# A change to a kernel

A Trainium2 kernel in raw Bass. Each change is traced through the code before it is run; then its result is given, and at the end why.

## The inputs

From the reference program:

~~~python
kernel_name = 'mk_gnn_preln_d4_gnn_r64_e9a030'
~~~

The reference program's inputs, by name, type and shape:

~~~text
x: float32 [100000, 128]
src: int32 [25000]
dst: int32 [25000]
edge_attr_128: float32 [25000, 128]
edge_attr_2: float32 [25000, 2]
L0_gnn_W_gea: float32 [128, 128]
L0_gnn_W_lin: float32 [128, 128]
L0_gnn_gamma: float32 [128]
L0_gnn_beta: float32 [128]
L1_gnn_W_lin: float32 [128, 128]
L1_gnn_att: float32 [4, 32]
L1_gnn_W_eb: float32 [4, 1]
L1_gnn_bias: float32 [128]
L1_gnn_W_res: float32 [128, 128]
L2_gnn_W: float32 [128, 384]
L3_gnn_W_l: float32 [128, 128]
L3_gnn_W_r: float32 [128, 128]
L3_gnn_b_l: float32 [128]
~~~

## The kernel

This version passes the check below. Parts that the changes do not touch are left out, as marked.

~~~python
import concourse.bass as bass
from concourse import mybir
from contextlib import ExitStack, contextmanager
f32 = mybir.dt.float32
bf16 = mybir.dt.bfloat16
i32 = mybir.dt.int32
ALU = mybir.AluOpType
ACT = mybir.ActivationFunctionType
AX = mybir.AxisListType
P = 125
J = 8
B = P * J
C = 128
# ... lines 14 to 22 left out
START = 64
FIRST = 16
# ... lines 25 to 41 left out
        self.by = {c: sum(p[3] == c for p in self.part) for c in "DA"}
        self.adders = sum(u.adds for u in units)
# ... lines 44 to 64 left out
def gnn_program(nc, x, src_pt, dst_pt, run_last, run_last_before, run_end_before, dst_next_pt, src_row, dst_row, dst_prev_row,
                edge_attr, edge_attr2_pt, w_gea, w_lin0, w_lin0_t, gamma, beta, w_lin1, att, w_eb, bias1, w_res1,
                w_self2, w_fwd2, w_bwd2, w_l3, w_r3, b_l3, out):
    N, E = x.shape[0], edge_attr.shape[0]
    NB, EIT, T = N // B, E // B, E // P
    assert NB * B == N and EIT * B == E and NB == 4 * EIT
    CW = C + 1
    PE_, DV, AC, GP, SP_ = nc.tensor, nc.vector, nc.scalar, nc.gpsimd, nc.sync
    def dram(name, shape, dt=f32):
        return nc.dram_tensor(name, shape, dt, kind="Internal").ap()
    slot_of = dram("slot_of", [N, 1], i32)
# ... lines 76 to 80 left out
    proj1 = dram("proj1", [2 * E, C])
# ... lines 82 to 84 left out
    fwd2 = dram("fwd2", [2 * E, C])
# ... lines 86 to 89 left out
    proj3 = dram("proj3", [2 * E, C])
# ... lines 91 to 101 left out
        sem = nc.alloc_semaphore(name)
# ... lines 103 to 105 left out
    used, fresh, primed = [], [], []
    def sem_of(ctx, name):
        return ctx.enter_context(cleared_semaphore(name))
    def dma_sem(ctx, name):
        sem = sem_of(ctx, name)
        fresh.remove(sem)
        primed.append(sem)
        return sem
    def prime(pool):
        for sem in primed:
# ... lines 116 to 120 left out
        for n, sem in enumerate(fresh):
# ... lines 122 to 124 left out
    def clear_semaphores():
        nc.clear_and_free_semaphores(used)
# ... lines 127 to 141 left out
    src_i = keep("src_i", [P, T], i32)
    dst_i = keep("dst_i", [P, T], i32)
# ... lines 144 to 148 left out
    lead_i = keep("lead_i", [P, T], i32)
    again = keep("again", [P, T])
    once_i = keep("once_i", [P, T], i32)
    slot_e = keep("slot_e", [P, T], i32)
    slot_v = keep("slot_v", [P, T], i32)
    reduced = keep("reduced", [P, T])
    slot_s = keep("slot_s", [P, T], i32)
    slot_d = keep("slot_d", [P, T], i32)
# ... lines 157 to 160 left out
    with ExitStack() as ctx:
        def tile(name, shape, dt=f32):
            return ctx.enter_context(nc.sbuf_tensor(name, shape, dt))
        nxt = tile("nxt", [P, T], i32)
        firsts, last = tile("firsts", [P, T], i32), tile("last", [P, EIT], i32)
# ... lines 166 to 177 left out
        after, after_col = tile("after", [1, EIT + 1]), tile("after_col", [EIT, 1])
        g_bank, a_bank, d_bank = (ctx.enter_context(nc.psum_tensor("c_" + n, [128, 512], f32)) for n in ("g", "a", "d"))
        loaded = sem_of(ctx, "c_loaded")
        dve = sem_of(ctx, "c_dve_step")
        idn = sem_of(ctx, "c_ident")
        moved = sem_of(ctx, "c_bias_moved")
        zset = sem_of(ctx, "c_zero_set")
        parted, kept = sem_of(ctx, "c_boundaries_found"), sem_of(ctx, "c_boundaries_stored")
        cleared, scanned, turned = sem_of(ctx, "c_next_cleared"), sem_of(ctx, "c_scanned"), sem_of(ctx, "c_turned")
# ... lines 187 to 213 left out
        def _(pool):
            GP.memset(ident[:, :], 0.0).then_inc(idn, 1)
# ... lines 216 to 218 left out
            GP.memset(later_tile[:, :], 1.0).then_inc(idn, 1)
# ... lines 220 to 222 left out
            GP.iota(slot_v[:, :], [[P, T]], base=E, channel_multiplier=1).then_inc(idn, 1)
            GP.iota(slot_e[:, :], [[P, T]], base=0, channel_multiplier=1).then_inc(idn, 1)
# ... lines 225 to 240 left out
        def _(v):
# ... lines 242 to 294 left out
            step(DV.tensor_copy(slot_d.rearrange("p (i j) -> p j i", j=J),
# ... lines 296 to 304 left out
        def _(a):
            a.wait_ge(zset, START + 1)
            for name in ("l1", "l3"):
# ... lines 308 to 314 stand in the diff
            for back, _, _, what in steps:
                if 0 <= n - back < count:
                    what(eng, n - back)
# ... lines 318 to 323 stand in the diff
                    what(eng, i - back if back else i)
        for n in range(end, count + last):
            peeled(n)
    class Stage:
        def __init__(self, ctx, tag, units, when=None, period=None, gram_bank=None, banks=4):
# ... lines 329 to 332 left out
            self.period = period or len(units)
# ... lines 334 to 336 left out
            s = lambda n: sem_of(ctx, f"{tag}_{n}")
# ... lines 338 to 357 left out
        def stats(self, v, i, k):
# ... lines 359 to 362 left out
            v.wait_ge(self.s_norm, i * (2 * n) + (2 * b + 2 - back * 2 * n + START))
            if self.u[k].ready:
                self.u[k].ready(v, i)
            for j in range(J):
                last = DV.bn_stats(st[:, j, :], x[:, j, :])
            last.then_inc(self.s_step, 1)
# ... lines 369 to 382 left out
        def coef(self, v, i, k):
            sm, n, u = self.sm[k % NST], self.plan.n, self.u[k]
            if u.known:
                b, back = self.plan.user(k, NST)
                v.wait_ge(self.s_norm, i * (2 * n) + (2 * b + 2 - back * 2 * n + START))
# ... lines 388 to 401 left out
        def norm(self, a, i, k):
# ... lines 403 to 406 left out
            if self.u[b].adds:
                a.wait_ge(self.s_xh, i * pl.adders + (pl.added(b) - back * pl.adders + START))
            scale, shift = self.factors(k)
            for j in range(J):
                ins = AC.activation(h[:, j, 0:C], self.u[k].x[:, j, :], ACT.Relu, scale=scale[:, j:j + 1],
                                    bias=shift[:, j:j + 1])
                if j % HALF == HALF - 1:
                    ins.then_inc(self.s_norm, 1)
        def turn(self, pe, i, k):
            pl, u, h = self.plan, self.u[k], self.h[k % NH]
            for half in range(2):
                pe.wait_ge(self.s_norm, START + i * (2 * pl.n) + 2 * k + half + 1)
# ... lines 419 to 456 left out
        def part(self, eng, i, k, half, q):
            n = self.plan.index(k, half, q)
            eng.wait_ge(self.s_mm, START + i * self.plan.parts + n + 1)
            return self.mm[n % self.banks][0:P, :].rearrange("p (j c) -> p j c", c=C)
        def vector(self, ends={}, at={}):
            steps = []
# ... lines 463 to 469 left out
        def scalar(self, ends={}, at={}):
            steps = []
# ... lines 472 to 479 left out
        def tensor(self, at={}):
            steps = []
# ... lines 482 to 491 left out
    class Tick:
# ... lines 493 to 511 left out
        def place(self, stage, at, before=None, back=1):
# ... lines 513 to 516 left out
        def end(self, v, i, layer):
# ... lines 518 to 524 left out
            if layer == 0:
                v.wait_ge(s.s_norm, START + i * (2 * s.plan.n) + 2 * k + 2)
                DV.tensor_tensor(xl[1][:, :, :], self.x0[:, :, :], s.h[k % NH][:, :, 0:C], ALU.add).then_inc(s.s_xh, 1)
                v.wait_ge(s.s_xh, START + i * s.plan.adders + s.plan.added(k))
# ... lines 529 to 540 left out
        def load(self, sp, i):
            s = self.stage
            wait_sp(sp, s.s_xh, i * s.plan.adders + (s.plan.added(self.k[0]) - s.plan.adders + START))
# ... lines 544 to 550 left out
        def moves(self, at={}):
            s = self.stage
            steps = [(s.when[self.k[0]] + 3 - s.period, 0, self.load)]
            last = at.get("store", (s.when[self.k[3]] + 3, 0))
            return steps + ([(*last, self.store)] if self.s_stored is not None else [])
    def wait_sw(pool, sem, value):
        pool.wait_ge(sem, value)
        pool.sem_inc(pool_passed, 1)
# ... lines 559 to 561 left out
    def gather(to, table, index):
        return GP.indirect_dma_start(out=to, out_offset=None, in_=table,
                                     in_offset=bass.IndirectOffsetOnAxis(ap=index, axis=0))
    def scatter(table, index, of, limit):
        return GP.indirect_dma_start(out=table, out_offset=bass.IndirectOffsetOnAxis(ap=index, axis=0), in_=of,
                                     in_offset=None, bounds_check=limit, oob_is_err=False)
# ... lines 568 to 573 left out
    class Chain:
        def __init__(self, sem, steps):
            self.sem, self.steps, self.n, self.i, self.eng = sem, steps, 0, None, None
        def start(self, eng, i):
            assert self.n in (0, self.steps), self.n
            self.eng, self.i, self.n = eng, i, 0
            return self.step
        def step(self, ins):
            self.n += 1
            assert self.n <= self.steps
            ins.then_inc(self.sem, 1)
# ... lines 585 to 591 stand in the diff
            self.V, self.width, self.drow, self.s_row = V, width, drow, s_row
            self.carry_bank, self.banks = carry_bank, banks
            per = 512 // width
# ... lines 595 to 597 left out
            s = lambda n: sem_of(ctx, f"{tag}_run_{n}")
            self.S, self.ends = t("S", [rows, J, P]), t("ends", [P, J * R])
            self.on, self.kept, self.total = t("on", [R, R]), t("kept", [R, width]), t("total", [P, J, width])
            if drow is not None:
                self.d8 = t("d8", [P + 1, J], i32)
            self.s_eq, self.s_step = s("equalities_ready"), s("step")
            self.s_carry, self.s_kept, self.s_sum, self.s_total = s("carry_in_psum"), s("carry_kept"), s("sum_in_psum"), s("sum_kept")
# ... lines 605 to 608 left out
        def load(self, sp, i):
            wait_sp(sp, self.s_sum, START + i * self.n)
# ... lines 611 to 618 left out
        def equalities(self, v, i):
            step = self.ch.start(v, i)
            v.wait_ge(self.s_sum, START + i * self.n)
# ... lines 622 to 627 left out
        def carry(self, pe, i):
            pe.wait_ge(self.s_eq, START + i + 1)
            pe.wait_ge(self.s_kept, START + i)
# ... lines 631 to 634 left out
        def keep_carry(self, a, i):
            a.wait_ge(self.s_carry, START + i + 1)
            self.moved(a, i)
            AC.activation(self.kept[:, :], self.carry_bank[0:R, :], ACT.Copy).then_inc(self.s_kept, 1)
        def move_carry(self, sp, i):
            wait_sp(sp, self.s_sum, START + i * self.n)
            wait_sp(sp, self.s_kept, START + i + 1)
            sp.dma_start(self.V[P:P + 1, :, :], self.kept[0:J, :]).then_inc(self.s_tail, 16)
        def moved(self, eng, i):
            eng.wait_ge(self.s_tail, START + i * 16)
# ... lines 645 to 647 left out
        def sums(self, *gs):
            def do(pe, i):
# ... lines 650 to 653 left out
                for g in gs:
# ... lines 655 to 659 left out
                    ins.then_inc(self.s_sum, 1)
            return do
        def keep_sums(self, *gs):
            def do(a, i):
                for g in gs:
                    a.wait_ge(self.s_sum, i * self.n + (g + 1 + START))
# ... lines 666 to 668 left out
        def used(self, eng, i):
            eng.wait_ge(self.s_sum, START + i * self.n)
        def ready(self, eng, i, g=None):
            g = self.n - 1 if g is None else g
            eng.wait_ge(self.s_total, i * self.n + (g + 1 + START))
    with ExitStack() as ctx:
        tile = lambda n, s, d=f32: ctx.enter_context(nc.sbuf_tensor("A_" + n, s, d))
        xu, xv = tile("xu", [P, J, C]), tile("xv", [P, J, C])
# ... lines 677 to 679 left out
        s_u, s_v = dma_sem(ctx, "A_src_rows"), dma_sem(ctx, "A_dst_rows")
        s_xg = [sem_of(ctx, f"A_x_block{n}") for n in range(4)]
        uU = Unit("U", xu, [("lin0", None, "A"), ("gea", None, "D")], adds=True,
                  ready=lambda v, i: v.wait_ge(s_u, FIRST + i * (16 * J) + 16 * J))
        uV = Unit("V", xv, [("lin0", None, "A")], adds=True,
                  ready=lambda v, i: v.wait_ge(s_v, FIRST + i * (16 * J) + 16 * J))
# ... lines 686 to 689 left out
        kU, kV, kG = 0, 2, (1, 3, 4, 5)
        st = Stage(ctx, "A", [uU, grams[0], uV, *grams[1:]], gram_bank=gram_bank, banks=3)
        pl = st.plan
# ... lines 693 to 697 left out
        drow, srow = tile("drow", [P + 1, B], i32), tile("srow", [P, B], i32)
# ... lines 699 to 703 left out
        hh = tile("hh", [P, J, C])
        none = tile("none", [P, 2 * CW])
# ... lines 706 to 713 stand in the diff
        counting = Chain(sem_of(ctx, "A_counting_step"), 2)
        s_once, s_cnt = sem_of(ctx, "A_once_ready"), sem_of(ctx, "A_later_counted")
        s_eqst = sem_of(ctx, "A_equalities_stored")
        s_last = sem_of(ctx, "A_last_slots_moved")
        runs = Runs(ctx, "A", V_all, 2 * C, s_dr, c_bank[:, 0:2 * C], [t_bank], drow=drow, stored=s_eqst)
        s_ag, s_both, s_crd = sem_of(ctx, "A_conv_ready"), sem_of(ctx, "A_conv_plus_y_ready"), sem_of(ctx, "A_corrections_read")
# ... lines 720 to 727 stand in the diff
        block = ctx.enter_context(nc.Block())
        @block.gpsimd
        def _(pool):
            GP.memset(upper[:, :], 1.0).then_inc(s_upper, 1)
            pool.wait_ge(s_upper, START + 1)
# ... lines 733 to 767 stand in the diff
            sp.dma_start(last_slot_row[:, :], slot_d[P - 1:P, :]).then_inc(s_last, 16)
            share = back.rearrange("(p r) c -> p (r c)", p=P)
# ... lines 770 to 781 left out
            def load_targets(sp, i):
                wait_sp(sp, runs.s_eq, START + i)
                sp.dma_start(drow[:, :], bcast_row(dst_row, i, P + 1)).then_inc(s_dr, 16)
# ... lines 785 to 787 left out
            def load_block(n):
                def do(sp, i):
                    wait_sp(sp, st.s_norm, i * (2 * pl.n) + (2 * kG[n] + 2 - 2 * pl.n + START))
# ... lines 791 to 793 left out
            def store_sum(k, n):
                def do(sp, i):
                    wait_sp(sp, st.s_xh, START + i * 2 + n)
                    split_load(sp, own(a0[k], i), a0b[k], s_sta[k])
                return do
            def store_y(sp, i):
                wait_sp(sp, st.s_done["A"], i * pl.by["A"] + pl.taken("A", kU))
# ... lines 801 to 819 left out
        def _(v):
# ... lines 821 to 825 left out
            for n in range(NH):
                last = DV.memset(st.h[n][:, :, C:CW], 1.0)
            last.then_inc(s_set, 1)
            v.wait_ge(s_upper, START + 2)
            def repeats(v, i):
# ... lines 831 to 841 left out
                DV.scalar_tensor_tensor(out=once_i[:, bass.ds(i * J, J)], in0=again[:, bass.ds(i * J, J)],
                                        scalar=float(N), in1=s8[:, :], op0=ALU.mult, op1=ALU.add).then_inc(s_once, 1)
            def add_h(v, i, k, to, x_, s_stored):
                v.wait_ge(s_stored, START + i * 32)
                v.wait_ge(st.s_norm, START + i * (2 * pl.n) + 2 * k + 2)
                DV.tensor_tensor(to[:, :, :], x_[:, :, :], st.h[k % NH][:, :, 0:C], ALU.add).then_inc(st.s_xh, 1)
# ... lines 848 to 871 left out
            def finish(v, i):
# ... lines 873 to 876 left out
                v.wait_ge(st.s_done["A"], i * pl.by["A"] + pl.taken("A", kV))
# ... lines 878 to 889 left out
        def _(a):
            a.wait_ge(s_set, START + 1)
# ... lines 892 to 895 left out
            def take_u(a, i):
                a.wait_ge(s_sty["S"], START + i * 32)
# ... lines 898 to 902 left out
            def keep_sums(g):
                def do(a, i):
                    if g == 0:
                        a.wait_ge(s_ag, START + i)
                    a.wait_ge(runs.s_sum, i * runs.n + (g + 1 + START))
# ... lines 908 to 916 left out
        def _(pe):
            pe.wait_ge(s_set, START + 1)
            PE_.matmul(gram_bank[:, 0:2 * CW], none[:, 0:C], none[:, :], start=True, stop=False)
            def carry(pe, i):
                pe.wait_ge(st.s_done["D"], i * pl.by["D"] + pl.taken("D", kU, 1, 1))
# ... lines 922 to 932 left out
    with ExitStack() as ctx:
# ... lines 934 to 941 left out
        step_ = sem_of(ctx, "N_dve_step")
        s_mm, s_std, s_moved = sem_of(ctx, "N_matmul"), sem_of(ctx, "N_std"), sem_of(ctx, "N_bias_moved")
        s_full = sem_of(ctx, "N_scaled")
        s_piece = sem_of(ctx, "N_pieces")
# ... lines 946 to 1004 left out
    with ExitStack() as ctx:
        tile = lambda n, s, d=f32: ctx.enter_context(nc.sbuf_tensor("W_" + n, s, d))
        x0, final = tile("x0", [P, J, C]), tile("final", [P, J, C])
        s_x0 = sem_of(ctx, "W_x_block")
        tick = Tick(x0, final, s_x0, None, 0)
        st = Stage(ctx, "W", tick.units, period=5)
# ... lines 1011 to 1017 left out
        def _(v):
            pipeline(v, st.period, st.vector(tick.ends()), 3)
        @block.scalar
        def _(a):
            pipeline(a, st.period, st.scalar(), 3)
        @block.tensor
        def _(pe):
            pipeline(pe, st.period, st.tensor(), 3)
    with ExitStack() as ctx:
        tile = lambda n, s, d=f32: ctx.enter_context(nc.sbuf_tensor("B_" + n, s, d))
        sem = lambda n: sem_of(ctx, "B_" + n)
        x0, final = tile("x0", [P, J, C]), tile("final", [P, J, C])
        s_x0, s_fin = sem("x_block"), sem("out_stored")
        a0b = {k: tile("a0" + k, [P, J, C]) for k in "DS"}
        yb = {k: tile("y0" + k, [P, J, C]) for k in "DS"}
        pj = {k: tile("proj" + k, [P, J, C]) for k in "DS"}
# ... lines 1034 to 1048 stand in the diff
        uS = Unit("S1", a0b["S"], [("lin1", None, "A"), ("sum1", bias3["l1"], "D")],
                  ready=lambda v, i: v.wait_ge(s_x1["S"], START + i + 1))
        uT = Unit("S2", x2s, [("self2", None, "A"), ("fwd2", None, "A"), ("bwd2", None, "A")],
                  ready=lambda v, i: v.wait_ge(st.s_done["D"], i * pl.by["D"] + pl.taken("D", kS, 1, 1)))
        t3, t2, t1, t0 = tick.units
        st = Stage(ctx, "B", [uS, t3, t2, t1, uT, t0, uD])
        kS, kT, kD = 0, 4, 6
        tick.place(st, (1, 2, 3, 5))
        pl = st.plan
        start_semaphores()
        block = ctx.enter_context(nc.Block())
        @block.gpsimd
        def _(pool):
# ... lines 1062 to 1084 stand in the diff
            def load(k, unit):
                def do(sp, i):
                    wait_sp(sp, st.s_done["D"], i * pl.by["D"] + pl.taken("D", unit, 1, 1, back=1))
# ... lines 1088 to 1090 left out
            def store(k, unit):
                def do(sp, i):
                    wait_sp(sp, st.s_done["A"], i * pl.by["A"] + pl.taken("A", unit))
                    split_load(sp, rows(proj1, i, E if k == "S" else 0), pj[k], s_pst[k])
                    wait_sp(sp, st.s_done["D"], i * pl.by["D"] + pl.taken("D", unit, 1, 1))
                    if k == "S":
                        split_load(sp, own(x2t["S"], i), x2s, s_xst)
# ... lines 1098 to 1111 left out
        def _(v):
# ... lines 1113 to 1123 left out
            def end(k, unit, to, s_stored):
# ... lines 1125 to 1154 left out
    with ExitStack() as ctx:
        tile = lambda n, s, d=f32: ctx.enter_context(nc.sbuf_tensor("C_" + n, s, d))
        sem = lambda n: sem_of(ctx, "C_" + n)
# ... lines 1158 to 1160 left out
        pu, pv = tile("pu", [P, J, C]), tile("pv", [P, J, C])
# ... lines 1162 to 1174 left out
        JH = J * H
        arg, ex = tile("arg", [P, 3 * JH + H]), tile("ex", [P, 3 * JH + H])
# ... lines 1177 to 1189 stand in the diff
        s_arg, s_ex, s_V = sem("exponents_ready"), sem("exp_ready"), sem("values_ready")
        s_x2 = sem("x2_ready")
        runs = Runs(ctx, "C", V_all, CH, s_dr, r_bank[:, 64:64 + CH], [t_bank])
        s_xst, s_2st = sem("stored_x2"), [sem(f"stored_part2{n}") for n in range(3)]
        tick = Tick(x0, final, s_x0, s_fin, 3 + EIT)
        uD = Unit("D2", x2b, [("self2", None, "A"), ("fwd2", None, "A"), ("bwd2", None, "A")],
                  ready=lambda v, i: v.wait_ge(s_x2, START + i + 1))
        st = Stage(ctx, "C", tick.units + [uD], period=6, when=[0, 1, 2, 3, 5], banks=3)
        kD = 4
        tick.place(st, range(4))
        pl = st.plan
# ... lines 1201 to 1205 left out
            return pv_kept[:, bass.ds((i % 2) * J, J), :]
        @block.gpsimd
# ... lines 1208 to 1238 stand in the diff
            sp.dma_start(eb_b[:, :], w_eb.to_broadcast([P, H])).then_inc(s_con2, 16)
            def load_boundaries(sp, i):
                wait_sp(sp, s_G, START + i)
# ... lines 1242 to 1248 left out
            def store_parts(sp, i):
                for q, to in enumerate((own(self2["D"], i), rows(fwd2, i), rows(bwd2, i))):
                    wait_sp(sp, st.s_done["A"], i * pl.by["A"] + pl.taken("A", kD, 1, q))
                    split_load(sp, to, part2[q], s_2st[q])
            pipeline(sp, st.period, tick.moves() + [(3 - 6, 2.5, runs.load), (-7, 1, load_boundaries), (-1, 1.5, load_res), (4, 4.5, store_x2),
# ... lines 1254 to 1257 left out
        def _(v):
# ... lines 1259 to 1261 left out
            DV.memset(f_last[:, :], -FAR).then_inc(s_set, 1)
            v.wait_ge(s_set, START + 1)
# ... lines 1264 to 1270 left out
            def logits(v, i):
                step = ch["logits"].start(v, i)
                v.wait_ge(s_ls, START + i + 1)
                v.wait_ge(s_pu, FIRST + i * (16 * J) + 16 * J)
# ... lines 1275 to 1282 left out
            def self_logits(v, i):
                step = ch["self"].start(v, i)
                v.wait_ge(s_kept, START + i + 1)
# ... lines 1286 to 1312 left out
            def values(v, i):
# ... lines 1314 to 1320 left out
                DV.tensor_tensor(before, before, f.unsqueeze(2).to_broadcast([R, H, HC]), ALU.mult).then_inc(s_V, 1)
            def finish(v, i):
# ... lines 1323 to 1336 left out
                v.wait_ge(st.s_norm, i * (2 * pl.n) + (2 * kD + 2 - 2 * pl.n + START))
# ... lines 1338 to 1342 left out
        def _(a):
            def keep_pv(a, i):
                a.wait_ge(s_pv, FIRST + i * (16 * J) + 16 * J)
                a.wait_ge(s_x2, i + (START - 1))
                AC.activation(kept_rows(i), pv[:, :, :], ACT.Copy).then_inc(s_kept, 1)
# ... lines 1348 to 1371 left out
        def _(pe):
            pe.wait_ge(s_set, START + 1)
# ... lines 1374 to 1387 left out
            def carry(pe, i):
                pe.wait_ge(s_V, START + i + 1)
# ... lines 1390 to 1394 left out
    with ExitStack() as ctx:
        tile = lambda n, s, d=f32: ctx.enter_context(nc.sbuf_tensor("D_" + n, s, d))
        sem = lambda n: sem_of(ctx, "D_" + n)
# ... lines 1398 to 1400 left out
        fu_all, bv = tile("fu", [P + 1, J, CW]), tile("bv", [P, J, CW])
        fu = fu_all[0:P]
# ... lines 1403 to 1405 left out
        Dt, r_all = tile("Dt", [P + 2, J, CW]), tile("r_all", [T // 2, 2, CW])
        not_last, l8 = tile("not_last", [P, 1]), tile("l8", [P, J])
# ... lines 1408 to 1420 stand in the diff
        s_freed = sem("adds_passed")
        s_fu, s_rg, s_add = (dma_sem(ctx, "D_" + n) for n in ("src_rows", "last_rows", "back_added"))
        s_dr, s_sr, s_sl, s_eq = sem("dst_row"), sem("src_row"), sem("self_loaded"), sem("equalities_ready")
        s_B, s_Bs = sem("back_in_psum"), sem("back_kept")
        runs = Runs(ctx, "D", fu_all, CW, s_dr, b_bank[0][:, 2 * CW:3 * CW], [t_bank], rows=P + 2)
        s_idx, s_sum, s_sst = sem("back_index_step"), sem("self_plus_mean"), sem("stored_self")
        ticks = [Tick(x0[k], final[k], s_x0[k], s_fin[k], 3 + 2 * EIT + k, 2, f"_{k}") for k in range(2)]
        st = Stage(ctx, "D", ticks[0].units + ticks[1].units, when=[0, 1, 2, 3, 5, 6, 7, 8], period=10, banks=2)
        ticks[0].place(st, range(4), ticks[1], 1)
        ticks[1].place(st, range(4, 8), ticks[0], 0)
        pl = st.plan
# ... lines 1432 to 1435 left out
        def _(pool):
            prime(pool)
# ... lines 1438 to 1469 stand in the diff
            def load_indices(sp, i):
                wait_sp(sp, s_eq, START + i)
                sp.dma_start(srow[:, :], bcast_row(src_row, i, P)).then_inc(s_sr, 16)
            def load_rows(sp, i):
                wait_sp(sp, s_bvm, START + i * len(GROUPS))
                runs.load(sp, i)
                sp.dma_start(runs.S[P + 1:P + 2].rearrange("p j q -> p (j q)"),
# ... lines 1477 to 1481 left out
            def load_self(sp, i):
                wait_sp(sp, s_sum, START + i)
                split_load(sp, selfb, own(self2["D"], i), s_sl)
            def store_sum(sp, i):
                wait_sp(sp, s_sum, START + i + 1)
# ... lines 1487 to 1493 left out
        def _(v):
# ... lines 1495 to 1498 left out
            DV.memset(r_all[:, :, :], 1.0).then_inc(s_set, 1)
            v.wait_ge(s_set, START + 1)
# ... lines 1501 to 1503 left out
            DV.tensor_tensor(by_pair(apart), pads[:, :].unsqueeze(1).to_broadcast([P, T // 2, 2]), by_pair(slot_s),
                             ALU.subtract).then_inc(s_idx, 1)
            v.wait_ge(s_idx, START + 1)
            DV.tensor_tensor(moved_on[:, :], apart[:, :], again[:, :], ALU.mult).then_inc(s_idx, 1)
            v.wait_ge(s_idx, START + 2)
            DV.tensor_tensor(idx[:, :], moved_on[:, :], slot_s[:, :], ALU.add).then_inc(s_set, 1)
            def same_source(v, i):
# ... lines 1511 to 1523 left out
                DV.tensor_tensor(firsts(idx), hit[:, :], firsts(slot_s), ALU.add).then_inc(s_ixr, 1)
# ... lines 1525 to 1531 left out
            def finish(v, i):
# ... lines 1533 to 1540 left out
                DV.tensor_tensor(sumb[:, :, :], meanb[:, :, :], selfb[:, :, :], ALU.add).then_inc(s_sum, 1)
# ... lines 1542 to 1544 left out
        def _(a):
            def keep_first(a, i):
                a.wait_ge(s_sum, START + i)
# ... lines 1548 to 1564 left out
            a.wait_ge(s_rg, FIRST + 32)
# ... lines 1566 to 1570 left out
        def _(pe):
            pe.wait_ge(s_set, START + 1)
            def carry(pe, i):
                pe.wait_ge(s_fu, FIRST + i * (16 * J) + 16 * J)
                pe.wait_ge(s_Bs, i * len(GROUPS) + (1 - len(GROUPS) + START))
                runs.carry(pe, i)
            def targets(pe, i):
                pe.wait_ge(s_masked, START + i + 1)
                pe.wait_ge(s_dr, START + i * 32 + 32)
# ... lines 1580 to 1598 left out
            pipeline(pe, st.period, st.tensor() + [(2, -1, carry), (2, 2, runs.sums(0)), (4, -1, runs.sums(1)),
                                                   (4, 0.5, runs.sums(2)), (3, -0.5, targets), (6, -0.5, backs)])
    with ExitStack() as ctx:
        tile = lambda n, s, d=f32: ctx.enter_context(nc.sbuf_tensor("E_" + n, s, d))
        sem = lambda n: sem_of(ctx, "E_" + n)
# ... lines 1604 to 1607 left out
        x4b = {k: tile("x4" + k, [P, J, C]) for k in "DS"}
        pj = {k: tile("proj" + k, [P, J, C]) for k in "DS"}
        rc8 = {k: tile("rc8" + k, [P, J]) for k in "DS"}
        s_in = {k: sem("loaded_" + k) for k in "DS"}
        s_x3 = {k: sem("x3_ready_" + k) for k in "DS"}
# ... lines 1613 to 1620 stand in the diff
        kk = {"D": 0, "S": 1}
        pl = st.plan
        ch = {k: Chain(sem("dve_step_" + k), 4) for k in "DS"}
        start_semaphores()
        block = ctx.enter_context(nc.Block())
        @block.gpsimd
        def _(pool):
# ... lines 1628 to 1640 stand in the diff
            def load(k, base):
                def do(sp, i):
                    wait_sp(sp, s_x3[k], START + i)
# ... lines 1644 to 1647 left out
            def store(k, base):
                def do(sp, i):
                    wait_sp(sp, st.s_done["A"], i * pl.by["A"] + pl.taken("A", kk[k]))
                    split_load(sp, rows(proj3, i, base), pj[k], s_pst[k])
                    wait_sp(sp, st.s_done["D"], i * pl.by["D"] + pl.taken("D", kk[k], 1, 1))
                    if k == "D":
                        split_load(sp, own(x4[k], i), x4b[k], s_xst)
# ... lines 1655 to 1660 left out
        def _(v):
            def start(k):
                def do(v, i):
# ... lines 1664 to 1671 left out
                    v.wait_ge(st.s_norm, i * (2 * pl.n) + (2 * n + 2 - 2 * pl.n + START))
# ... lines 1673 to 1676 left out
            def end(k):
                def do(v, i):
# ... lines 1679 to 1681 left out
                    else:
                        v.wait_ge(s_out, FIRST + i * (16 * J))
# ... lines 1684 to 1688 left out
            DV.tensor_tensor(far[:, :], slot_s[:, :], slot_v[:, :], ALU.not_equal).then_inc(s_idx, 1)
            v.wait_ge(s_idx, START + 1)
            DV.scalar_tensor_tensor(out=outs[:, :], in0=far[:, :], scalar=float(N), in1=src_i[:, :],
                                    op0=ALU.mult, op1=ALU.add).then_inc(s_idx, 1)
            pipeline(v, st.period, st.vector({0: end("D"), 1: end("S")}) + [(-1, 3, start("D")), (1, 3, start("S"))])
        @block.scalar
        def _(a):
# ... lines 1696 to 1700 left out
            pipeline(a, st.period, st.scalar({0: proj("D"), 1: proj("S")}))
        @block.tensor
        def _(pe):
            pipeline(pe, st.period, st.tensor())
    with ExitStack() as ctx:
        tile = lambda n, s, d=f32: ctx.enter_context(nc.sbuf_tensor("F_" + n, s, d))
        sem = lambda n: sem_of(ctx, "F_" + n)
# ... lines 1708 to 1720 stand in the diff
        start_semaphores()
        block = ctx.enter_context(nc.Block())
        @block.gpsimd
        def _(pool):
# ... lines 1725 to 1744 stand in the diff
            def load_x4(sp, i):
                wait_sp(sp, s_res, START + i)
                split_load(sp, x4d, own(x4["D"], i), s_ld)
            pipeline(sp, 1, [(-1, 1, runs.load), (0, 0, load_x4), (0, 0.5, runs.move_carry)])
        @block.vector
        def _(v):
            runs.clear()
            DV.memset(pu[:, :, C:CW], 1.0).then_inc(s_set, 1)
            v.wait_ge(s_set, START + 1)
            def finish(v, i):
# ... lines 1755 to 1760 left out
                v.wait_ge(s_ld, START + i * 32 + 32)
                v.wait_ge(s_out, FIRST + i * (16 * J))
                DV.tensor_tensor(outb[:, :, :], meanb[:, :, :], x4d[:, :, :], ALU.add).then_inc(s_res, 1)
# ... lines 1764 to 1772 left out
        def _(pe):
            pe.wait_ge(s_set, START + 1)
            def add_up(pe, i):
                pe.wait_ge(s_pu, FIRST + i * (16 * J) + 16 * J)
# ... lines 1777 to 1801 left out
    before = np.concatenate([none, ends[:-1, J - 1]])[None, :]
# ... lines 1803 to 1821 left out
~~~

## The check

Each version is built for the chip and then run in the instruction-level simulator with its race detector on. The run must end, and the outputs must be finite and agree with the reference within bounds. A version can fail by a data race, a semaphore race, a deadlock, NaN or inf, wrong values, a read of memory that it has not written, or a refusal by the build. The simulator fills memory that was never written with NaN and refuses most reads of bytes that still belong to an earlier tile. The race detector takes semaphore waits and drains, with what follows from them, as order. Queue order serves between TensorE's matmuls and transposes, except in the row-tile case below; on another engine it does not order a compute instruction's write after an earlier compute instruction's read, whatever the distance. It also counts as data races, when nothing orders them, two engines on one PSUM bank and 32-partition quadrant, reads included; two matmuls from different row tiles of one tiling mode into one bank and quadrant; and two Pool instructions in which different Q7 cores both read or both write the same 16 partitions, the cores being counted from each operand's start partition. A wait on an engine's compute instruction covers its earlier compute instructions. Most reads of SBUF or PSUM bytes last written under another tensor's name are refused, padding included.

## Change 1, to the kernel above

~~~diff
--- before.py
+++ after.py
@@ -308,7 +308,7 @@
                 for q in range(3):
                     a.dma_start(bias3[name][q:q + 1, :], piece[name][:, q, :]).then_inc(moved, 16)
             a.wait_ge(moved, START + 16 * 6)
-    def pipeline(eng, period, steps, count=EIT, tail=0):
+    def pipeline(eng, period, steps, count=EIT, tail=0, unroll=False):
         steps = sorted(((s // period, s % period, r, what) for s, r, what in steps), key=lambda t: t[1:3])
         first, last = min(t[0] for t in steps), max(t[0] for t in steps)
         def peeled(n):
@@ -318,6 +318,8 @@
         for n in range(first, last):
             peeled(n)
         end = max(last, count + first - tail)
+        if unroll:
+            end = last
         if end > last:
             with eng.Fori(last, end) as i:
                 for back, _, _, what in steps:
@@ -585,7 +587,10 @@
             self.eng.wait_ge(self.sem, self.i * self.steps + (self.n + START))
         def passed(self, eng, i):
             eng.wait_ge(self.sem, i * self.steps + (self.steps + START))
-    NAMED = 6
+    NAMED = 4
+    NAME_AFTER = (3, 7)
+    def column(t, i, j):
+        return t[:, i * J + j:i * J + j + 1]
     class Runs:
         def __init__(self, ctx, tag, V, width, s_row, carry_bank, banks, drow=None, stored=None, rows=P + 1):
             self.stored = stored
@@ -706,8 +711,6 @@
         zero = tile("zero", [P, J * CW])
         s8, l8 = tile("s8", [P, J], i32), tile("l8", [P, J])
         later = tile("later", [P, J])
-        src8, dst8 = tile("src8", [P, J], i32), tile("dst8", [P, J], i32)
-        once8, slot8 = tile("once8", [P, NAMED], i32), tile("slot8", [P, NAMED], i32)
         s_upper, s_set = sem_of(ctx, "A_upper_set"), sem_of(ctx, "A_constants_set")
         s_gl, s_dr, s_sr = sem_of(ctx, "A_gate_loaded"), sem_of(ctx, "A_dst_row"), sem_of(ctx, "A_src_row")
         s_gate = sem_of(ctx, "A_gate_ready")
@@ -720,8 +723,7 @@
         division = [Chain(sem_of(ctx, f"A_division_step{n}"), 2) for n in range(2)]
         s_sta = {k: sem_of(ctx, "A_stored_x_plus_h_" + k) for k in "DS"}
         s_sty = {k: sem_of(ctx, "A_stored_y_" + k) for k in "DS"}
-        s_cols2 = sem_of(ctx, "A_target_columns")
-        s_cols, s_map = sem_of(ctx, "A_source_columns"), dma_sem(ctx, "A_slot_named")
+        s_map = dma_sem(ctx, "A_slot_named")
         s_gram = sem_of(ctx, "A_gram_done")
         s_zset, s_zero = sem_of(ctx, "A_zeros_set"), sem_of(ctx, "A_back_cleared")
         start_semaphores()
@@ -733,35 +735,27 @@
             GP.affine_select(out=upper[:, :], in_=upper[:, :], compare_op=ALU.is_gt, fill=0.0, base=0,
                              pattern=[[1, P]], channel_multiplier=-1).then_inc(s_upper, 1)
             prime(pool)
-            NAME_AFTER = (2, 5, 7)
             def name_slot(pool, i, n):
                 wait_sw(pool, s_map, FIRST + i * (16 * NAMED) + 16 * n)
-                scatter(slot_of[:, :], once8[:, n:n + 1], slot8[:, n:n + 1], N - 1).then_inc(s_map, 16)
+                scatter(slot_of[:, :], column(once_i, i, n), column(slot_v, i, n), N - 1).then_inc(s_map, 16)
             def fetch_sources(pool, i):
-                pool.wait_ge(s_u, FIRST + i * (16 * J))
-                GP.tensor_copy(src8[:, :], src_i[:, bass.ds(i * J, J)]).then_inc(s_cols, 1)
                 pool.wait_ge(s_once, START + i + 1)
-                pool.wait_ge(s_map, FIRST + i * (16 * NAMED))
-                GP.tensor_copy(once8[:, :], once_i[:, bass.ds(i * J, NAMED)]).then_inc(s_cols, 1)
-                GP.tensor_copy(slot8[:, :], slot_v[:, bass.ds(i * J, NAMED)]).then_inc(s_cols, 1)
-                wait_sw(pool, s_cols, START + i * 3 + 3)
-                wait_sw(pool, st.s_norm, i * (2 * pl.n) + (2 * kU + 2 - 2 * pl.n + START))
-                wait_sw(pool, st.s_xh, i * pl.adders + (START - 1))
+                if i > 0:
+                    pool.wait_ge(st.s_norm, i * (2 * pl.n) + (2 * kU + 2 - 2 * pl.n + START))
+                    pool.wait_ge(st.s_xh, i * pl.adders + (START - 1))
                 for j in range(J):
-                    gather(xu[:, j, :], x[:, :], src8[:, j:j + 1]).then_inc(s_u, 16)
+                    gather(xu[:, j, :], x[:, :], column(src_i, i, j)).then_inc(s_u, 16)
                     if j in NAME_AFTER:
                         name_slot(pool, i, NAME_AFTER.index(j))
             def fetch_targets(pool, i):
-                pool.wait_ge(s_v, FIRST + i * (16 * J))
-                GP.tensor_copy(dst8[:, :], dst_i[:, bass.ds(i * J, J)]).then_inc(s_cols2, 1)
-                wait_sw(pool, s_cols2, START + i + 1)
-                wait_sw(pool, st.s_norm, i * (2 * pl.n) + (2 * kV + 2 - 2 * pl.n + START))
-                wait_sw(pool, st.s_xh, START + i * pl.adders)
+                if i > 0:
+                    pool.wait_ge(st.s_norm, i * (2 * pl.n) + (2 * kV + 2 - 2 * pl.n + START))
+                    wait_sw(pool, st.s_xh, START + i * pl.adders)
                 for j in range(J):
-                    gather(xv[:, j, :], x[:, :], dst8[:, j:j + 1]).then_inc(s_v, 16)
+                    gather(xv[:, j, :], x[:, :], column(dst_i, i, j)).then_inc(s_v, 16)
                     if j in NAME_AFTER:
                         name_slot(pool, i, NAMED // 2 + NAME_AFTER.index(j))
-            pipeline(pool, 1, [(0, 0, fetch_sources), (0, 1, fetch_targets)])
+            pipeline(pool, 1, [(0, 0, fetch_sources), (0, 1, fetch_targets)], unroll=True)
             pool.wait_ge(s_map, FIRST + 16 * NAMED * EIT)
         @block.sync
         def _(sp):
@@ -1034,15 +1028,13 @@
         res = tile("res", [P, J, C])
         x2s = tile("x2s", [P, J, C])
         part2 = [tile(f"part2{n}", [P, J, C]) for n in range(3)]
-        lead8, slot8 = tile("lead8", [P, J], i32), tile("slot8", [P, J], i32)
         s_in = {k: sem("loaded_" + k) for k in "DS"}
         s_x1 = {k: sem("x1_ready_" + k) for k in "DS"}
         bn_step = {k: Chain(sem("bn_step_" + k), 2) for k in "DS"}
         s_pst = {k: sem("stored_proj_" + k) for k in "DS"}
         s_rst, s_xst = sem("stored_res"), sem("stored_x2")
         s_2st = [sem(f"stored_part2{n}") for n in range(3)]
-        s_cols, s_map = sem("source_columns"), dma_sem(ctx, "B_source_named")
-        s_lcols, s_lmap = sem("lead_columns"), dma_sem(ctx, "B_lead_named")
+        s_map, s_lmap = dma_sem(ctx, "B_source_named"), dma_sem(ctx, "B_lead_named")
         tick = Tick(x0, final, s_x0, s_fin, 3)
         uD = Unit("D1", a0b["D"], [("lin1", None, "A"), ("res1", bias3["l1"], "D")],
                   ready=lambda v, i: v.wait_ge(s_x1["D"], START + i + 1))
@@ -1062,23 +1054,15 @@
             prime(pool)
             LATE = J - NAMED
             def name_sources(pool, i):
-                pool.wait_ge(s_map, FIRST + i * (16 * LATE))
-                GP.tensor_copy(lead8[:, 0:LATE], once_i[:, bass.ds(i * J + NAMED, LATE)]).then_inc(s_cols, 1)
-                GP.tensor_copy(slot8[:, 0:LATE], slot_v[:, bass.ds(i * J + NAMED, LATE)]).then_inc(s_cols, 1)
-                wait_sw(pool, s_cols, START + i * 2 + 2)
                 for n in range(LATE):
                     wait_sw(pool, s_map, FIRST + i * (16 * LATE) + 16 * n)
-                    scatter(slot_of[:, :], lead8[:, n:n + 1], slot8[:, n:n + 1], N - 1).then_inc(s_map, 16)
-            pipeline(pool, 1, [(0, 0, name_sources)])
+                    scatter(slot_of[:, :], column(once_i, i, NAMED + n), column(slot_v, i, NAMED + n), N - 1).then_inc(s_map, 16)
+            pipeline(pool, 1, [(0, 0, name_sources)], unroll=True)
             pool.wait_ge(s_map, FIRST + 16 * LATE * EIT)
             def name_leads(pool, i):
-                pool.wait_ge(s_lmap, FIRST + i * (16 * J))
-                GP.tensor_copy(lead8[:, :], lead_i[:, bass.ds(i * J, J)]).then_inc(s_lcols, 1)
-                GP.tensor_copy(slot8[:, :], slot_e[:, bass.ds(i * J, J)]).then_inc(s_lcols, 1)
-                wait_sw(pool, s_lcols, START + i * 2 + 2)
                 for j in range(J):
-                    scatter(slot_of[:, :], lead8[:, j:j + 1], slot8[:, j:j + 1], N - 1).then_inc(s_lmap, 16)
-            pipeline(pool, 1, [(0, 0, name_leads)])
+                    scatter(slot_of[:, :], column(lead_i, i, j), column(slot_e, i, j), N - 1).then_inc(s_lmap, 16)
+            pipeline(pool, 1, [(0, 0, name_leads)], unroll=True)
             pool.wait_ge(s_lmap, FIRST + 16 * T)
         @block.sync
         def _(sp):
@@ -1177,13 +1161,10 @@
         den, gd, ed = (tile(n, [P, J, H]) for n in ("den", "gd", "ed"))
         resb, x2b = tile("resb", [P, J, C]), tile("x2b", [P, J, C])
         part2 = [tile(f"part2{n}", [P, J, C]) for n in range(3)]
-        src8, pu8 = tile("src8", [P, J], i32), tile("pu8", [P, J], i32)
-        ss8, sd8 = tile("ss8", [P, J], i32), tile("sd8", [P, J], i32)
         t_bank, r_bank = psum("T"), psum("R")
         l_bank = psum("L")
         s_con, s_con2, s_set = sem("att_loaded"), sem("eb_loaded"), sem("constants_set")
         s_pu, s_pv, s_slots = (dma_sem(ctx, "C_" + n) for n in ("src_rows", "dst_rows", "slots_fetched"))
-        s_cols, s_src, s_tgt = sem("slots_copied"), sem("sources_copied"), sem("targets_copied")
         s_dr, s_rl = sem("equalities_loaded"), sem("res_loaded")
         s_lg, s_ls, s_kept = sem("logits_ready"), sem("self_logits_ready"), sem("pv_kept")
         s_lT, s_lgT, s_G, s_R = sem("logits_turned"), sem("logits_row_ready"), sem("maximum_ready"), sem("maximum_turned")
@@ -1208,31 +1189,20 @@
         def _(pool):
             prime(pool)
             def target_rows(pool, i):
-                pool.wait_ge(s_pv, FIRST + i * (16 * J))
-                GP.tensor_copy(sd8[:, :], slot_d[:, bass.ds(i * J, J)]).then_inc(s_tgt, 1)
-                pool.wait_ge(s_kept, START + i)
-                wait_sw(pool, s_tgt, START + i + 1)
+                if i > 0:
+                    wait_sw(pool, s_kept, START + i)
                 for j in range(J):
-                    gather(pv[:, j, :], proj1[:, :], sd8[:, j:j + 1]).then_inc(s_pv, 16)
-            def take_slots(pool, i):
-                pool.wait_ge(s_slots, FIRST + i * (16 * J) + 16 * J)
-                wait_sw(pool, s_pu, FIRST + i * (16 * J))
-                GP.tensor_copy(pu8[:, :], ss8[:, :]).then_inc(s_cols, 1)
-                GP.tensor_copy(slot_s[:, bass.ds(i * J, J)], ss8[:, :]).then_inc(s_cols, 1)
+                    gather(pv[:, j, :], proj1[:, :], column(slot_d, i, j)).then_inc(s_pv, 16)
             def find_slots(pool, i):
-                pool.wait_ge(s_slots, FIRST + i * (16 * J))
-                GP.tensor_copy(src8[:, :], src_i[:, bass.ds(i * J, J)]).then_inc(s_src, 1)
-                pool.wait_ge(s_cols, START + i * 2)
-                wait_sw(pool, s_src, START + i + 1)
                 for j in range(J):
-                    gather(ss8[:, j:j + 1], slot_of[:, :], src8[:, j:j + 1]).then_inc(s_slots, 16)
+                    gather(column(slot_s, i, j), slot_of[:, :], column(src_i, i, j)).then_inc(s_slots, 16)
             def source_rows(pool, i):
-                pool.wait_ge(s_cols, START + i * 2 + 2)
-                wait_sw(pool, s_V, START + i)
+                if i > 0:
+                    pool.wait_ge(s_V, START + i)
+                wait_sw(pool, s_slots, FIRST + i * (16 * J) + 16 * J)
                 for j in range(J):
-                    gather(pu[:, j, :], proj1[:, :], pu8[:, j:j + 1]).then_inc(s_pu, 16)
-            pipeline(pool, 1, [(0, 0, target_rows), (0, 0.1, take_slots), (-1, 0.2, find_slots), (0, 0.3, source_rows)])
-            pool.wait_ge(s_cols, START + 2 * EIT)
+                    gather(pu[:, j, :], proj1[:, :], column(slot_s, i, j)).then_inc(s_pu, 16)
+            pipeline(pool, 1, [(0, 0, target_rows), (-1, 0.2, find_slots), (0, 0.3, source_rows)], unroll=True)
         @block.sync
         def _(sp):
             sp.dma_start(att_b[:, :], att.to_broadcast([P, C])).then_inc(s_con, 16)
@@ -1408,13 +1378,10 @@
         srow = tile("srow", [P, B], i32)
         s8, rc8 = tile("s8", [P, J], i32), tile("rc8", [P, J])
         idx, apart = tile("idx", [P, T], i32), tile("apart", [P, T])
-        idx8 = tile("idx8", [P, J], i32)
-        from8 = tile("from8", [P, J], i32)
         selfb, meanb, sumb = tile("selfb", [P, J, C]), tile("meanb", [P, J, C]), tile("sumb", [P, J, C])
         GROUPS = [range(0, 2), range(2, 5), range(5, 8)]
         t_bank, b_bank = psum("T"), [psum(f"B{n}") for n in range(len(GROUPS))]
         s_set = sem("constants_set")
-        s_from, s_ix = sem("sources_copied"), sem("index_copied")
         s_bv, s_Dt, s_rr, s_lr = sem("targets_kept"), sem("target_rows_loaded"), sem("last_rows_stored"), sem("last_equalities")
         s_bvm, s_masked = sem("targets_in_psum"), sem("target_rows_masked")
         s_ixr = sem("index_ready")
@@ -1438,32 +1405,27 @@
             pool.wait_ge(s_set, START + 2)
             def sources(p):
                 def do(pool, i):
-                    if p == 0:
-                        pool.wait_ge(s_fu, FIRST + i * (16 * J))
-                        GP.tensor_copy(from8[:, :], slot_s[:, bass.ds(i * J, J)]).then_inc(s_from, 1)
-                        wait_sw(pool, s_from, START + i + 1)
+                    if p == 0 and i > 0:
                         wait_sw(pool, runs.s_sum, START + i * runs.n)
                     for j in (2 * p, 2 * p + 1):
-                        gather(fu[:, j, 0:C], fwd2[:, :], from8[:, j:j + 1]).then_inc(s_fu, 16)
+                        gather(fu[:, j, 0:C], fwd2[:, :], column(slot_s, i, j)).then_inc(s_fu, 16)
                 return do
             for h in range(2):
                 gather(r_all[:, h, 0:C], bwd2[:, :], last_slots[:, h:h + 1]).then_inc(s_rg, 16)
             def add_back(m):
                 def do(pool, i):
                     if m == 0:
-                        pool.wait_ge(s_add, FIRST + i * (16 * J))
                         wait_sw(pool, s_ixr, START + i + 1)
-                        GP.tensor_copy(idx8[:, :], idx[:, bass.ds(i * J, J)]).then_inc(s_ix, 1)
-                        wait_sw(pool, s_ix, START + i + 1)
                     wait_sw(pool, s_Bs, i * len(GROUPS) + ((2 * m + 2) // 3 + 1 + START))
                     pool.wait_ge(s_add, i * (16 * J) + (32 * m + FIRST))
                     pool.sem_inc(s_freed, 1)
                     for n in (2 * m, 2 * m + 1):
                         GP.indirect_dma_start(out=back[:, :], in_=bs[:, n, :], in_offset=None, compute_op=ALU.add,
-                                              out_offset=bass.IndirectOffsetOnAxis(ap=idx8[:, n:n + 1], axis=0))\
+                                              out_offset=bass.IndirectOffsetOnAxis(ap=column(idx, i, n), axis=0))\
                             .then_inc(s_add, 16)
                 return do
-            pipeline(pool, 4, [(p, 0, sources(p)) for p in range(4)] + [(4 + m, 1, add_back(m)) for m in range(J // 2)])
+            pipeline(pool, 4, [(p, 0, sources(p)) for p in range(4)] + [(4 + m, 1, add_back(m)) for m in range(J // 2)],
+                     unroll=True)
             pool.wait_ge(s_add, FIRST + 16 * T)
         @block.sync
         def _(sp):
@@ -1613,8 +1575,7 @@
         s_pst = {k: sem("stored_proj_" + k) for k in "DS"}
         s_xst = sem("stored_x4_D")
         outs, far = tile("outs", [P, T], i32), tile("far", [P, T])
-        put8 = tile("put8", [P, J], i32)
-        s_idx, s_put, s_out = sem("places_ready"), sem("places_copied"), dma_sem(ctx, "E_rows_written")
+        s_idx, s_out = sem("places_ready"), dma_sem(ctx, "E_rows_written")
         units = [Unit(k + "3", x3b[k], [("l3", None, "A"), ("r3", bias3["l3"], "D")],
                       ready=lambda v, i, k=k: v.wait_ge(s_x3[k], START + i + 1)) for k in "DS"]
         st = Stage(ctx, "E", units, when=[0, 2], period=4)
@@ -1628,13 +1589,10 @@
             prime(pool)
             pool.wait_ge(s_idx, START + 2)
             def put(pool, i):
-                pool.wait_ge(s_out, FIRST + i * (16 * J))
-                GP.tensor_copy(put8[:, :], outs[:, bass.ds(i * J, J)]).then_inc(s_put, 1)
-                wait_sw(pool, s_put, START + i + 1)
                 wait_sw(pool, st.s_done["D"], i * pl.by["D"] + pl.taken("D", kk["S"], 1, 1))
                 for j in range(J):
-                    scatter(out[:, :], put8[:, j:j + 1], x4b["S"][:, j, :], N - 1).then_inc(s_out, 16)
-            pipeline(pool, 1, [(0, 0, put)])
+                    scatter(out[:, :], column(outs, i, j), x4b["S"][:, j, :], N - 1).then_inc(s_out, 16)
+            pipeline(pool, 1, [(0, 0, put)], unroll=True)
             pool.wait_ge(s_out, FIRST + 16 * T)
         @block.sync
         def _(sp):
@@ -1708,13 +1666,11 @@
         pu_all = tile("pu", [P + 1, J, CW])
         pu = pu_all[0:P]
         rc8 = tile("rc8", [P, J])
-        from8, lead8 = (tile(n, [P, J], i32) for n in ("from8", "lead8"))
         x4d, meanb, outb = (tile(n, [P, J, C]) for n in ("x4d", "meanb", "outb"))
         t_banks = [ctx.enter_context(nc.psum_tensor(f"F_T{n}", [128, 512], f32)) for n in range(3)]
         c_bank = ctx.enter_context(nc.psum_tensor("F_carry", [128, 512], f32))
         s_pu, s_out = dma_sem(ctx, "F_src_rows"), dma_sem(ctx, "F_rows_written")
-        s_set, s_from, s_lead, s_dr, s_ld = (sem(n) for n in (
-            "constants_set", "slots_copied", "leads_copied", "dst_row", "x4_D_loaded"))
+        s_set, s_dr, s_ld = (sem(n) for n in ("constants_set", "dst_row", "x4_D_loaded"))
         s_res = sem("rows_ready")
         runs = Runs(ctx, "F", pu_all, CW, s_dr, c_bank[:, 0:CW], t_banks)
         ch = {n: Chain(sem("step_" + n), c) for n, c in (("finish", 3),)}
@@ -1725,20 +1681,15 @@
             prime(pool)
             pool.wait_ge(s_set, START + 1)
             def fetch(pool, i):
-                runs.used(pool, i)
-                pool.wait_ge(s_pu, FIRST + i * (16 * J))
-                GP.tensor_copy(from8[:, :], slot_s[:, bass.ds(i * J, J)]).then_inc(s_from, 1)
-                wait_sw(pool, s_from, START + i + 1)
+                if i > 0:
+                    wait_sw(pool, runs.s_sum, START + i * runs.n)
                 for j in range(J):
-                    gather(pu[:, j, 0:C], proj3[:, :], from8[:, j:j + 1]).then_inc(s_pu, 16)
+                    gather(pu[:, j, 0:C], proj3[:, :], column(slot_s, i, j)).then_inc(s_pu, 16)
             def put(pool, i):
-                pool.wait_ge(s_out, FIRST + i * (16 * J))
-                GP.tensor_copy(lead8[:, :], lead_i[:, bass.ds(i * J, J)]).then_inc(s_lead, 1)
-                wait_sw(pool, s_lead, START + i + 1)
                 wait_sw(pool, s_res, START + i + 1)
                 for j in range(J):
-                    scatter(out[:, :], lead8[:, j:j + 1], outb[:, j, :], N - 1).then_inc(s_out, 16)
-            pipeline(pool, 1, [(-1, 0, fetch), (0, 1, put)])
+                    scatter(out[:, :], column(lead_i, i, j), outb[:, j, :], N - 1).then_inc(s_out, 16)
+            pipeline(pool, 1, [(-1, 0, fetch), (0, 1, put)], unroll=True)
             pool.wait_ge(s_out, FIRST + 16 * T)
         @block.sync
         def _(sp):
~~~

### Trace

1. The diff in order.
   - `pipeline` gains `unroll`, which sets `end = last` so that every trip is peeled.
   - `NAMED` goes from 6 to 4, `NAME_AFTER` becomes `(3, 7)`, and a helper `column(t, i, j)` is added.
   - Block A loses `src8, dst8, once8, slot8, s_cols, s_cols2`. Gathers and scatters index `src_i, dst_i, once_i, slot_v` directly. Waits on `s_u` and `s_v` go, and the others are skipped at `i == 0`.
   - Block B loses `lead8, slot8, s_cols, s_lcols` and the per-batch waits on `s_lmap`.
   - Block C loses `src8, pu8, ss8, sd8, s_cols, s_src, s_tgt` and the whole of `take_slots`. `find_slots` writes `slot_s` directly.
   - Block D loses `from8, idx8, s_from, s_ix`.
   - Block E loses `put8, s_put`.
   - Block F loses `from8, lead8, s_from, s_lead`.

2. The peeled trips. `end = last`, so `if end > last` fails and `for n in range(end, count + last): peeled(n)` follows `range(first, last)`. For C, `first = -1` and `last = 0`. Trip n=-1 runs only `find_slots(0)`. Trip n=0 runs all three steps. Trip n=EIT-1 skips `find_slots(EIT)` by `0 <= n - back < count`. For D, the steps lie at 0 to 7 with period 4, so backs are 0 and 1; each batch runs once. `i` is a Python integer, so `if i > 0` and `column` are static. No trip is lost.

3. The naming counts. `fetch_sources` names indices 0 and 1, and `fetch_targets` names `NAMED // 2 + 0/1`, which is 2 and 3. Each batch gives 4*16 = 64 to `s_map`, matching `i * (16 * NAMED) + 16 * n` and the final `16 * NAMED * EIT`. In B, `LATE` = 4 and the columns are 4 to 7. All eight are named once, each after the wait for the one before. This closes on `wait_sw(pool, s_map, ...)`.

4. The new operands. Can a column of `[P, T]` be an index? It is `[P, 1]` with dim 0 stepping one row of the tensor, which is how the Trainium skill's SBUF page requires partitions to be reached, and 4-byte elements stay aligned. `once_i` is written by the vector engine before `.then_inc(s_once, 1)`, and `pool.wait_ge(s_once, START + i + 1)` covers batch i. `slot_v` and `slot_e` come from iota in the first block. SBUF use shrinks.

5. Block A reuse. Can `fetch_sources(1)` mix its `s_u` increments with batch 0's wait? It first waits for `s_norm` of kU in batch 0. The norm depends on the statistics, and the unit's `ready` makes the vector engine wait `s_u >= 16 + 128` before them. All batch 0 increments are therefore in before the next gather. The same chain holds for `s_v`. At i=0 the skipped values are at or below START, so nothing was being held there.

6. Block B. `name_leads` now issues all T scatters with no wait between batches. The one printed wait on `s_lmap` is the final `FIRST + 16 * T`, which needs every increment, so no partial count is trusted. Scatters within a batch were already unordered, and the lead columns appear to carry distinct targets; the lines that build `lead_i` are left out.

7. Block C, the order of issue. The steps are `(0, 0, target_rows), (-1, 0.2, find_slots), (0, 0.3, source_rows)`, sorted here by their second number, as the period is 1. In trip n the Pool queue has `target_rows(n)`, then `find_slots(n+1)`, then `source_rows(n)`. Before the change `take_slots(n)` stood at 0.1 and waited `s_slots >= FIRST + n*128 + 128` ahead of `find_slots(n+1)`. That wait left with the block.

8. With numbers:
   - Trip -1: `find_slots(0)` issues 8 gathers into `slot_s` columns 0 to 7, each adding 16 to `s_slots`. The full value for the batch is 16 + 128 = 144.
   - Trip 0: `target_rows(0)` skips its wait because `i > 0` is false, and issues 8 gathers on `s_pv`. `find_slots(1)` has no wait at all and issues 8 more gathers on `s_slots`, for columns 8 to 15.
   - `source_rows(0)` then runs `wait_sw(pool, s_slots, FIRST + i * (16 * J) + 16 * J)`, that is 144, with sixteen gathers possibly outstanding and a possible total of 272.

   Could any wait have ended batch 0 before batch 1 was issued? `find_slots` prints none and `target_rows(0)` has none at i=0. Nothing does.

9. Does issue on one Pool queue save it? The DMA page of the Trainium skill says that two DMAs in flight sharing one semaphore let the wait for the earlier pass on the later one's early engine completions, and that completion is not ordered across the 16 engines. So 144 can be reached by increments of batch 1 while a gather of batch 0 is still short. The wait can be met by different increments.

10. A middle trip, n=3. `target_rows(3)` waits `s_kept >= START + 3`. `keep_pv(2)` waits on `s_pv` and `s_x2`, and `s_x2` concerns at most batch 1, so neither covers `s_slots` of batch 3. `source_rows(2)` waited for `s_slots` of batch 2 only. `find_slots(4)` is again issued before batch 3 is confirmed. On the last trip no later batch is issued, so 16 + 128*EIT is sound. The fault needs EIT of at least 2; `kept_rows` with `i % 2` and the `i > 0` guards are written for that.

11. What follows if the wait passes early: `gather(pu[:, j, :], proj1[:, :], column(slot_s, i, j))` reads indices whose writer may not have landed. That is also an unordered write and read of `slot_s`, but it comes from the same ambiguous wait.

12. The rest of C. `source_rows(i)` waits `s_V >= START + i`. Values of batch i-1 presumably follow its logits, which wait for `s_pu` in full; the line joining them is left out. `target_rows(i)` waits `s_kept`, and `keep_pv` waited on `s_pv` in full, so those two semaphores stay one batch at a time.

13. Blocks D to F.
   - D: `sources(0)` waits for `runs.s_sum` of the previous batch; `carry` waited `s_fu` in full before it. `add_back` keeps `pool.wait_ge(s_add, i * (16 * J) + (32 * m + FIRST))`, which at m=0 equals the removed wait.
   - E: `put(i)` waits for the vector engine's end of S, which waited `s_out >= FIRST + i*128`.
   - F: `fetch(i+1)` waits for the sums of batch i, which waited `s_pu`. `put(i)` waits `s_res`, set after `s_out >= FIRST + i*128`.

   Only `s_slots` lost its separation.

14. Weighing. No deadlock or build refusal shows in the printed lines. The one fault is in block C: two batches of gathers are in flight on `s_slots` while a wait for the first is pending. That the later batch is issued before the first is confirmed follows from program order in every trip but the last. The read of `slot_s` before it is filled is secondary. The forecast is a semaphore race on `s_slots`; the remaining doubt is whether the detector credits order to gathers of one Pool queue.

Verdict before the run: it fails with a semaphore race (chance of passing: 17 in 100).

### Result

The version failed with a semaphore race.

~~~text
SemaphoreRace: Pool (I-8173) waits for semaphore $111 C_slots_fetched >= 144, which can be met by Pool (I-8102) (incremented it to 32), Pool (I-8105) (incremented it to 48), Pool (I-8108) (incremented it to 64), Pool (I-8111) (incremented it to 80), Pool (I-8114) (incremented it to 96), Pool (I-8117) (incremented it to 112), Pool (I-8120) (incremented it to 128), Pool (I-8123) (incremented it to 144) and also by Pool (I-8150) (incremented it to 160), Pool (I-8153) (incremented it to 176), Pool (I-8156) (incremented it to 192), Pool (I-8159) (incremented it to 208), Pool (I-8162) (incremented it to 224), Pool (I-8165) (incremented it to 240), Pool (I-8168) (incremented it to 256), Pool (I-8171) (incremented it to 272): on hardware the wait may pass after either.
~~~

## Trying a fix

Steps 7 to 9 found this fault. The wait for `C_slots_fetched` >= 144 is `source_rows(0)`; its own eight increments end at 144, and those to 272 belong to `find_slots(1)`. A repair can land batch i-1 before `find_slots(i)` issues; the removed wait did that.

~~~diff
--- before.py
+++ after.py
@@ -1195,4 +1195,6 @@
                     gather(pv[:, j, :], proj1[:, :], column(slot_d, i, j)).then_inc(s_pv, 16)
             def find_slots(pool, i):
+                if i > 0:
+                    wait_sw(pool, s_slots, FIRST + i * (16 * J))
                 for j in range(J):
                     gather(column(slot_s, i, j), slot_of[:, :], column(src_i, i, j)).then_inc(s_slots, 16)
~~~

`find_slots(1)` now waits for 144 before its first gather, so its increments come after the ones that `source_rows(0)` counts, and the same holds for every later batch. The new wait needs only gathers already issued, so it adds no cycle. The other shared DMA semaphores keep one batch in flight by the printed waits. The remaining risk is a second fault in blocks D to F, which the run may not have reached, since several of their consumers are left out. Chance of passing: 87 in 100.

The patched version passed the check.

The run confirms that a wait for batch i-1 ahead of `find_slots(i)` removes the race; the patched version was not run on a chip. It cures the fault and gives up only the overlap of two batches of slot gathers. Sorting `find_slots` behind `source_rows` would put the later increments after the wait, which is also in order; that was not run. The forecast's "keep one batch in flight" is false of `s_lmap`: `name_leads` issues T scatters with no wait between batches.

## Why change 1 failed

The rule is that of the Trainium skill's DMA page, cited in step 9. An increment that a wait does not count is safe when it is ordered after the wait or after the increments counted. Before the change, `take_slots` at 0.1 and the `s_slots` wait inside `find_slots` gave that order. On a chip `column(slot_s, i, j)` could be read stale and the wrong rows of `proj1` fetched (not run).

The trace in hindsight. The right cause was reached, and steps 7 to 9 decided it. Step 13 is false in "Only `s_slots` lost its separation": `s_lmap` lost its per-batch waits too, as step 6 itself records. It is harmless to the count, since the only printed wait left on it is `FIRST + 16 * T`, which needs every increment. Step 1 is too wide in saying that block A's other waits are skipped at `i == 0`: the wait on `s_once` and those on `s_map` in `name_slot` still stand there, and step 4 rightly relies on the first. Step 14 is also too wide in "every trip but the last": trip -1 issues only `find_slots(0)` and no wait is pending in it. Its doubt, whether gathers of one Pool queue count as ordered, is settled for their increments in this wait: the checker gives them no such credit. Steps 6 and 12 leaned on left-out lines, for distinct lead targets and for the path from `s_pu` to `s_V`; the patched version keeps both arrangements and passed.

To carry over. When staging copies are removed from a software-pipelined DMA loop, look at each shared semaphore on which a wait counts one batch while later batches follow. It is enough that the wait for that batch's full count, or another wait that implies it, still stands before the next batch is issued. A semaphore with only one wait, for all its increments, needs no such order.
